# A change to a kernel

A Trainium2 kernel in raw Bass for eight cores. Each change is traced through the code before it is run; then its result is given, and at the end why.

## The inputs

From the reference program:

~~~python
kernel_name = 'mk_prb_d2_jaxref_r4_139f95'
~~~

The reference program's inputs, by name, type and shape, before any split over the cores:

~~~text
L0_attn_x: float32 [4, 1024, 256]
L0_attn_W_qkv: float32 [256, 768]
L0_attn_b_qkv: float32 [768]
L0_attn_W_out: float32 [256, 256]
L0_attn_b_out: float32 [256]
L0_ffn_Wq: float32 [256, 256]
L0_ffn_routers: float32 [255, 256]
L0_ffn_leaf_keys: float32 [256, 256]
L0_ffn_leaf_values: float32 [256, 256]
L0_ffn_Wout_w: float32 [256, 256]
L0_ffn_Wout_b: float32 [256]
L1_attn_W_kqv: float32 [256, 768]
L1_attn_b_kqv: float32 [768]
L1_attn_W_o: float32 [256, 256]
L1_attn_b_o: float32 [256]
L1_ffn_router_w: float32 [256, 8]
L1_ffn_gate_w: float32 [8, 256, 256]
L1_ffn_up_w: float32 [8, 256, 256]
L1_ffn_down_w: float32 [8, 256, 256]
L1_ffn_shared_gate_w: float32 [256, 512]
L1_ffn_shared_up_w: float32 [256, 512]
L1_ffn_shared_down_w: float32 [512, 256]
~~~

## The kernel

This version passes the check below. Parts that the changes do not touch are left out, as marked.

~~~python
from contextlib import ExitStack
import concourse.bass as bass
from concourse import mybir
F32 = mybir.dt.float32
BF16 = mybir.dt.bfloat16
F32R = mybir.dt.float32r
ACT = mybir.ActivationFunctionType
ALU = mybir.AluOpType
AX = mybir.AxisListType
P = 128
B, T, D = 4, 1024, 256
CORES = 8
PER_SEQ = CORES // B
TB = T // P
OWN = TB // PER_SEQ
C = OWN * P
KD = D // P
H, DK = 16, 16
NODE, DEPTH = 255, 8
E, ES = 8, 2
EA = E + ES
FF = 256
EPS = 1e-5
SCALE = 1.0 / DK ** 0.5
NEG = -1.0e30
LOWEST = -3.0e38
G4 = 4
NG = H // G4
RUNS = [(3, 0, 0), (2, 0, 1), (1, 0, 2)]
PART_AT = ((0, 1, 2), (2, 1, 0))
ROWS = sum(n for n, _, _ in RUNS) * DK
MAXR = 3
TG = 8
GT = P // TG
Q4 = 4
UT = P // Q4
CH = 2
NCH = TB // CH
CT_ = CH * P
ROWS_0 = ROWS + TG
MX = GT * MAXR
ROWS_1 = ROWS + MAXR + OWN
KQ_UNITS = [(0, 0), (2, 0), (0, 1), (1, 0), (3, 0), (1, 1)]
A_UNITS = [(hh, i, part) for hh in range(G4) for i in range(OWN) for part in range((2 * (i + 1) * P + C - 1) // C)]
NU = len(A_UNITS)
NQ = 2 * EA
SHARED = 2 * ES
D_LAG = 3
WW = 3
NHS, NHR = 3, 3
GU = 3
ACC, CTX_BANK = 3, 5
OUT_BANK = 6
BANKS_ALONE, BANKS_BESIDE, BANKS_LAST, BANKS_END = (4, 5, 6, 7, 0, 1, 2, 3), (5, 6, 7), (4, 6, 7), (4,)
class Steps:
    def __init__(self, eng, sem):
        self.eng, self.sem, self.n = eng, sem, 0
    def did(self, instruction):
        instruction.then_inc(self.sem, 1)
        self.n += 1
        self.eng.wait_ge(self.sem, self.n)
def spread(main, other):
    merged, k = [], 0
    for i, item in enumerate(main):
        merged += [item] * (item is not None)
        upto = len(other) * (i + 1) // len(main)
        merged += other[k:upto]
        k = upto
    return merged
def key_tile(j):
    return 2 * (j % OWN) + j // OWN
def a_width(i, part):
    return min(C, 2 * (i + 1) * P - part * C)
def slot(i):
    order = []
    def of(kind, j, quads=False):
        if 0 <= j < TB:
            order.extend([(kind, 0, Q4 * j + b) for b in range(Q4)] if quads else [(kind, 0, j)])
    chunk = i // CH + (2 if i % CH else 1)
    odd, even = ((i % CH == p) * (chunk < NCH) for p in (1, 0))
    tiles, sides = range(CH * chunk, CH * (chunk + 1)), (2 * chunk, 2 * chunk + 1)
    of("max0", i, True)
    of("norm1", i - 3)
    of("neg0", i)
    of("exp0", i - 1, True)
    order += [("norm0", 0, j) for j in tiles] * odd
    of("ctx0", i - 2)
    of("leafT0", i - 1)
    of("llow0", i - 1)
    order += [("qk0", 0, u) for u in sides] * even
    of("clow0", i - 2)
    if i + 1 >= TB - CH:
        of("stack0", i + 1)
    of("vg0", i + 1)
    of("turn1", i - 3)
    order += [("turn0", 0, j) for j in tiles] * odd
    of("pv0", i - 1)
    of("cload0", i - 1)
    order += [("split0", 0, u) for u in sides] * even + [("low0", 0, j) for j in tiles] * odd
    of("low1", i - 3)
    of("out0", i - 2)
    of("add0", i - 2)
    of("negT0", i)
    of("stats1", i - 2)
    of("tree0", i + 1)
    of("vload0", i + 1)
    if CH <= i + CH < TB - CH:
        of("stack0", i + CH)
    return order
def expert_order():
    order = []
    for q in range(NQ + D_LAG):
        for e, lag in (("G", 0), ("X", 1), ("U", 0), ("D", D_LAG), ("M", 0)):
            if 0 <= q - lag < NQ:
                order.append((e, 0, q - lag))
        if q in (0, 1):
            order.append((("route", "routeT")[q], 0, 0))
        n, odd = divmod(q - D_LAG - 1 + 2 * WW, 2)
        if not odd and WW <= n < EA:
            order += [("WH", 0, n), ("WL", 0, n)]
        elif odd and WW <= n + 1 and n + 2 < EA:
            order.append(("wload", 0, n + 2))
    return order + [("YE", 0, 0)]
def keys_order():
    order = [e for u in range(len(KQ_UNITS)) for e in [("KQ", 0, u)] + [("KS", 0, u - 1)] * (u > 0)]
    order += [("V", 0, 0), ("KS", 0, len(KQ_UNITS) - 1)]
    return order + [("V", 0, j) for j in range(1, TB)]
def find_max(g):
    order, of_head = [], NU // G4
    for u in range(NU):
        hh, k = divmod(u, of_head)
        order.append(("A", g, u))
        if k == 2 and hh > 0:
            order.append(("NT", g, hh - 1))
        if k == of_head - 1:
            order.append(("N", g, hh))
    return order + [("NT", g, G4 - 1)]
LEAD = 8
OUTPUT = [[("O1", 0, 0), ("O2", 0, 0)], [], [("O3", 0, 0)], [("O4", 0, n) for n in range(OWN)]]
LOAD = (45, 45, 36, 36, 25, 25, 15, 15)
def attention_order():
    steps = [(g, t) for g in range(NG) for t in range(TB)]
    maxima = [e for g in range(1, NG) for e in find_max(g)]
    per_group, at = len(maxima) // (NG - 1), LEAD
    order, end = [("S0", 0, 0), ("S1", 0, 0)] + [("YT", 0, j) for j in range(OWN)], []
    for k, (g, t) in enumerate(steps):
        upto = min(len(maxima), LEAD + per_group * g + per_group * sum(LOAD[:t + 1]) // sum(LOAD))
        found, at = maxima[at:upto], max(at, upto)
        cut = [len(found) * m // 4 for m in range(5)]
        main = [(e, *steps[k + 1]) for e in ("S0", "S1") if k + 1 < len(steps)] + [("PV", g, t)]
        to = order if g < NG - 1 else end
        for m in range(4):
            to += found[cut[m]:cut[m + 1]] + main[m:m + 1]
        if t == 1 and g > 0:
            to.append(("CT", g - 1, 0))
        if t == TB - 1:
            to.append(("CE", g, 0))
        if g == NG - 1 and 2 <= t < 2 + len(OUTPUT):
            to += OUTPUT[t - 2]
    end += [("CT", NG - 1, 0), ("O1", 0, 1), ("O2", 0, 1), ("O3", 0, 1)] + [("O4", 0, OWN + n) for n in range(OWN)]
    return order, end
def orders():
    first = range(CH)
    enter = lambda tiles: [(e, 0, j) for e in ("norm0", "turn0") for j in tiles]
    low = lambda tiles: [("low0", 0, j) for j in tiles]
    alone = enter(first) + [("weights0", 0, 0)] + low(first) + [("weights0", 0, 1)]
    alone += [("qk0", 0, 0), ("qk0", 0, 1), ("split0", 0, 0), ("split0", 0, 1), ("weights0", 0, 2)] + [("stack0", 0, j) for j in first]
    alone += [("vg0", 0, 0), ("tree0", 0, 0), ("vload0", 0, 0), ("stats0", 0, 1)] + enter(range(CH, 2 * CH)) + low(range(CH, 2 * CH))
    for i in range(OWN + 2):
        alone += slot(i) + ([("wload0", 0, 0)], [], [("wload", 0, 0)], [("wload", 0, 1)], [], [])[i]
        if i >= WW:
            n = i - WW
            alone += [("wload", 0, n + 1)] * (n > 0) + [("WH", 0, n), ("WL", 0, n)]
    alone.insert(alone.index(("exp0", 0, Q4)), ("weights0", 0, 3))
    rest = [e for i in range(OWN + 2, TB + 3) for event in slot(i)
            for e in [event] + [None] * (3 if i > TB and event[0] in ("ctx0", "clow0", "add0", "norm1", "turn1") else 0)]
    cut = rest.index(("low1", 0, OWN - 1)) + 7
    alone += rest[:cut] + [("logits", 0, 0)]
    beside = rest[cut:]
    experts, end = expert_order(), 5
    lead = find_max(1)[:LEAD]
    beside = spread(beside + keys_order() + find_max(0), experts[:-end]) + spread(lead, experts[-end:])
    return alone, beside, *attention_order()
ALONE, BESIDE, LAST, END = orders()
ORDER = ALONE + BESIDE + LAST + END
LAST_READ = {"turn0": "xlow_ready", "qk0": "qk_whole", "vg0": "tanh_done", "max0": "m0_maxed", "negT0": "nr0_ready",
             "exp0": "e0_ready", "pv0": "c0_evac", "leafT0": "llow_ready", "out0": "x2_done",
             "turn1": "blow_ready1", "logits": "lg_evac", "routeT": "cmbT_ready", "KQ": "kq_evac", "V": "v_evac",
             "A": "a_maxed", "NT": "nr_ready", "YT": "y_added", "CT": "cn_done", "O1": "wolow_ready"}
PER_GROUP = {"A": NU, "NT": G4, "CT": 1}
KEPT = {("G", 0, 0): [0], ("U", 0, 0): [1], ("G", 0, 1): [2], ("D", 0, 0): range(ACC, ACC + KD), ("PV", 0, 0): [CTX_BANK],
        ("O3", 0, 0): [OUT_BANK, OUT_BANK + 1]}
def share_banks():
    bank, before, last = {}, {}, {}
    for part, ring in ((ALONE, BANKS_ALONE), (BESIDE, BANKS_BESIDE), (LAST, BANKS_LAST), (END, BANKS_END)):
        turn = 0
        for event in part:
            if event[0] in LAST_READ:
                bank[event] = ring[turn % len(ring)]
                turn += 1
                before[event] = [last[bank[event]]] if bank[event] in last else []
                last[bank[event]] = event
            elif event in KEPT:
                before[event] = [last[n] for n in KEPT[event] if n in last]
    return bank, before
BANK, BANK_BEFORE = share_banks()
def build(nc, x, rows, w_qkv, b_qkv, w_out, b_out0, wq, routersT, leafT, woutT, wout_b, w_kqv, b_kqv, b_cols, w_o,
          b_o, router_w, w_gate, w_up, w_down, out):
    ctx = ExitStack()
    with ctx:
        def sb(name, shape, dt=F32):
            return ctx.enter_context(nc.sbuf_tensor(name, shape, dt))
# ... lines 213 to 241 left out
        LG = sb("LG", [P, OWN, E])
        LP = sb("LP", [P, OWN, E])
        CMB = sb("CMB", [P, OWN, E])
# ... lines 245 to 248 left out
        AREA = 40224
        base = nc.sbuf_base
        arena = sb("arena", [P, AREA])
        free, pieces = [0], []
        def take(shape, dt=F32, rows=P):
            words = 1
            for n in shape:
                words *= n
            if dt == BF16:
                words //= 2
            pieces.append(nc.alloc_sbuf_tensor_at(f"piece{len(pieces)}", [rows, *shape], dt, offset=base + 4 * free[0]))
            free[0] += (words + 7) // 8 * 8
            assert free[0] <= AREA, free[0]
            return pieces[-1][(slice(None),) * (1 + len(shape))]
        w0_r = take([2, KD, 3 * D], F32R)
        rq_r, wout_r, lw_r = (take([2, KD, D], F32R) for _ in range(3))
        KS0, QS0 = [take([CH, Q4, H, UT], BF16)], [take([CH, Q4, H, UT], BF16)]
        XF0 = [take([CH, Q4, KD, UT]) for _ in range(2)]
        parts0 = [take([CH, Q4, 3, KD, UT], BF16) for _ in range(2)]
        V0 = [take([GT, 32]) for _ in range(2)]
        nrT = [take([P], BF16) for _ in range(2)]
        Vt = [take([H, DK]) for _ in range(2)]
# ... lines 271 to 278 left out
        experts_at = free[0]
        free[0] = 0
        partsK = take([KD, 3, T], BF16)
        partsQ = take([KD, 3, C], BF16)
        KS = [take([G4, T], BF16) for _ in range(2)]
        QS = [take([G4, C], BF16) for _ in range(2)]
        vaug = take([TB, H, 32])
        XF = [take([C]) for _ in range(2)]
        assert free[0] <= experts_at
        free[0] = experts_at
# ... lines 289 to 295 left out
        HS = [take([C]) for _ in range(NHS)]
        HR = [take([2, C], F32R) for _ in range(NHR)]
        end_at = free[0]
        free[0] = staging_at
        wout_s, wo_s = (take([KD, D]) for _ in range(2))
        wq_s, rT_s, lT_s, wwT_s = (take([KD, D]) for _ in range(4))
        w0_s = take([KD, 3 * D])
        free[0] = end_at - KD * 3 * D
        w1_s = take([KD, 3 * D])
        free[0] = experts_at + (WW - 1) * 2 * KD * 3 * FF
        braw = take([5 * D], rows=1)
        blow = take([4 * D], F32R, rows=1)
        free[0] = hidden_at
        KS0.append(take([CH, Q4, H, UT], BF16))
        QS0.append(take([CH, Q4, H, UT], BF16))
        assert free[0] <= end_at - KD * 3 * D
        free[0] = experts_at
        KS += [take([G4, T], BF16) for _ in range(2)]
        QS += [take([G4, C], BF16) for _ in range(2)]
        PT = [take([G4, C]) for _ in range(2)]
        ctxN = take([OWN, D])
        CA = take([C])
        cT = [take([2, C], F32R) for _ in range(KD)]
        YT = take([KD, C])
        assert free[0] <= end_at
        PS = ctx.enter_context(nc.psum_tensor("PS", [P, 8, C], F32))
        scr_rows = nc.dram_tensor("scr_rows", rows.shape, BF16).ap()
        scr_qk0 = nc.dram_tensor("scr_qk0", (NCH, 2, CH, Q4, 3, DK, H // KD, KD, UT), BF16).ap()
        scr_v0 = nc.dram_tensor("scr_v0", (TB, H, TG, GT, DK), F32).ap()
        scr_c0 = nc.dram_tensor("scr_c0", (TB, Q4, 2 * KD, DK // KD, H, P // Q4), F32).ap()
        scr_k = nc.dram_tensor("scr_k", (KD, 3, DK, H // KD, T), BF16).ap()
        scr_q = nc.dram_tensor("scr_q", (KD, 3, DK, H // KD, C), BF16).ap()
        scr_cmb = nc.dram_tensor("scr_cmb", (E, C), F32).ap()
        scr_own = nc.dram_tensor("scr_own", (2, TG, UT), BF16).ap()
# ... lines 330 to 335 left out
        s = {name: ctx.enter_context(nc.semaphore(name)) for name in (
            "folds_loaded bcols_loaded x0_loaded x1_loaded others_loaded w0_loaded wv_loaded w_loaded rows_stored own_stored "
            "own_loaded rows_copied1 rows_copied2 const_done zeros_ready pick_ready fold_done high_done low_done "
            "rest_done brow_loaded bsum_ready blow_ready bias_ready consts_ready ones_ready raw0 raw1 ehigh_done elow_done "
            "d_step p_step "
            "var_ready rstd_ready xn_ready xT_done xhigh_ready xlow_ready qk_done qk_whole qk_evac split_ready "
            "partsq_stored partsk_stored stacked0 stacked1 stacked2 stacked3 stacked4 stacked5 stacked6 stacked7 proj_done v0_ready tanh_done gate_ready "
# ... lines 343 to 356 left out
        def bank_reads(event):
            return [(s[LAST_READ[kind]], g * PER_GROUP.get(kind, 0) + n + 1) for kind, g, n in BANK_BEFORE.get(event, ())]
        def buffer0(j):
            return 1 if j // CH == 1 else 0
        LAST_IN_PLACE = {j: max((b for b in range(j) if (buffer0(b), b % CH) == (buffer0(j), j % CH)), default=None) for j in range(TB)}
        STACK_DMAS = 2 * len(RUNS)
        def tokens(j, n=P):
            return slice(j % OWN * P, j % OWN * P + n)
        def quad_columns(stack_, rows_, u, c):
            j, b = divmod(u, Q4)
            return stack_[buffer0(j)][0:rows_, j % CH, c, :, :].rearrange("p h (t b) -> p b (h t)", b=Q4)[:, b, :]
        def key_columns(part, half_):
            return part.rearrange("p (s c t) -> p s c t", c=2, t=P)[:, :, half_, :]
# ... lines 370 to 377 left out
        def _(sp):
# ... lines 379 to 381 left out
            def load_expert(e):
                if e >= 2:
                    sp.wait_ge(s["elow_done"], e - 1)
                for o, w in enumerate((w_gate, w_up, w_down)):
                    sp.dma_start(raw[e % 2][:, :, o * FF:(o + 1) * FF], wv(w[e])).then_inc(raw_loaded[e % 2], 16)
            def load_runs(dst, keys, part, sem):
                at = 0
                for n, q_part, k_part in RUNS:
                    sp.dma_start(dst[at * DK:(at + n) * DK, :, :], part(k_part if keys else q_part, n)).then_inc(sem, 16)
                    at += n
            def copy_rows(j, sem):
                for stack_ in (QS0, KS0):
                    place, first = (stack_[b][ROWS:ROWS_0, k, :, :, :].rearrange("p c h t -> p (c h t)")
                                    for b, k in ((buffer0(j), j % CH), (0, 0)))
                    sp.dma_start(place, first).then_inc(sem, 16)
            sp.dma_start(xs[:, 0:CH, :], xv[:, 0:CH, :]).then_inc(s["x0_loaded"], 16)
            sp.dma_start(w0_s[:, :, 0:2 * D], wv(w_qkv)[:, :, 0:2 * D]).then_inc(s["w0_loaded"], 16)
# ... lines 399 to 401 left out
            for dst, src in ((wq_s, wq), (rT_s, routersT), (lT_s, leafT), (wwT_s, woutT)):
                sp.dma_start(dst, wv(src)).then_inc(s["folds_loaded"], 16)
            for o, src in ((BV0, row(b_qkv)[:, 2 * D:3 * D]), (BOUT, row(b_out0)), (4 * D, row(wout_b)),
                           (BV, row(b_kqv)[:, 2 * D:3 * D]), (BO, row(b_o))):
                sp.dma_start(braw[:, o:o + D], src).then_inc(s["brow_loaded"], 16)
            sp.wait_ge(s["own_stored"], 2 * 16)
            for stack_, src in ((QS0, rows_q0), (KS0, rows_k0)):
                to = stack_[0][ROWS:ROWS_0, 0, :, :, :].rearrange("p c h t -> p (c h) t")
                sp.dma_start(to, src.unsqueeze(1).to_broadcast([TG, Q4 * H, UT])).then_inc(s["own_loaded"], 16)
            sp.dma_start(xs[:, OWN:TB, :], xv[:, OWN:TB, :]).then_inc(s["others_loaded"], 16)
            for kind, g, n in ORDER:
                if kind == "split0":
                    ch, side = divmod(n, 2)
                    sp.wait_ge(s["split_ready"], n + 1)
                    sp.dma_start(scr_qk0[ch, side].rearrange("j c a d h b t -> (d h) (j c a) (b t)"),
                                 parts0[side].rearrange("p j c a b t -> p (j c a) (b t)")).then_inc(s[("partsq_stored", "partsk_stored")[side]], 16)
                elif kind == "stack0":
                    ch, j = divmod(n, CH)
                    buf = buffer0(n)
                    sp.wait_ge(s["partsq_stored"], 16 * (ch + 1))
                    sp.wait_ge(s["partsk_stored"], 16 * (ch + 1))
                    if ch == 1:
                        sp.wait_ge(s["low_done"], 2)
                    elif ch > 1:
                        sp.wait_ge(s["e0_scored"], Q4 * (LAST_IN_PLACE[n] + 1))
                    for dst, side in ((KS0[buf], 1), (QS0[buf], 0)):
# ... lines 428 to 430 left out
                        sp.wait_ge(s["own_loaded"], 2 * 16)
                        copy_rows(1, s["rows_copied1"])
                    elif n == 1:
                        sp.wait_ge(s["low_done"], 2)
                        for to in range(CH, 2 * CH):
                            copy_rows(to, s["rows_copied2"])
                elif kind == "vg0":
                    sp.wait_ge(s["v0_ready"], n + 1)
                    sp.dma_start(scr_v0[n].rearrange("g t c d -> (t c) g d"), Vt[n % 2]).then_inc(v0_stored[n % 2], 16)
                elif kind == "vload0":
                    sp.wait_ge(s["ones_ready"], 2)
                    sp.wait_ge(v0_stored[n % 2], 16 * (n // 2 + 1))
                    if n >= 2:
# ... lines 444 to 464 left out
                elif kind == "KS" and n in (3, 4) or kind == "YE":
                    for g_ in {3: (0,), 4: (1,), 0: (2, 3)}[n]:
                        sp.wait_ge(s["parts_stored"], 32 * (1 if g_ < 2 else 2))
                        if g_ == 0:
                            sp.wait_ge(s["rows_stored"], 16)
# ... lines 470 to 482 left out
        def _(pool):
            G = nc.gpsimd
            step = Steps(pool, s["p_step"])
            for side in range(2):
                own = flat_in[side * K0 + MAXR * P:(side + 1) * K0].rearrange("(r t g) -> r t g", t=TG, g=GT)
                G.dma_start(scr_own[side].rearrange("r (t b) -> r t b", b=Q4), own[:, :, 0:Q4]).then_inc(s["own_stored"], 16)
            G.dma_start(scr_rows, rows).then_inc(s["rows_stored"], 16)
            G.memset(one[:, :], 1.0)
            step.did(G.memset(half[:, :], -0.5))
            def power(at, n, count):
                pool.wait_ge(s["var_ready"], count)
                G.tensor_tensor(rstd[:, at:at + n], var[:, at:at + n], half[:, 0:n], ALU.pow).then_inc(s["rstd_ready"], 1)
            step.did(G.memset(ident[:, :], 0.0))
            step.did(G.affine_select(out=ident[:, :], in_=ident[:, :], compare_op=ALU.not_equal, fill=1.0,
                                     base=0, pattern=[[-1, P]], channel_multiplier=1))
            G.tensor_scalar(ones_r[:, :], ident[:, :], 0.0, 1.0, ALU.mult, ALU.add).then_inc(s["consts_ready"], 1)
            G.memset(bias_r[:, :].bitcast(F32), 0.0).then_inc(s["zeros_ready"], 1)
            power(0, CH, 1)
            pool.wait_ge(s["blow_ready"], 1)
            G.dma_start(bias_r[1:2, :], blow.bitcast(F32)).then_inc(s["bias_ready"], 16)
            for i in range(2):
                G.memset(V0[i][:, :, DK:32], 1.0).then_inc(s["ones_ready"], 1)
            power(CH, CH, 2)
            step.did(G.memset(mask_q[:, :], 0.0))
            step.did(G.memset(mask_k[:, :], 0.0))
            step.did(G.affine_select(out=mask_q[:, :], in_=mask_q[:, :], compare_op=ALU.is_ge, fill=NEG,
                                     base=0, pattern=[[-1, P]], channel_multiplier=1))
            step.did(G.affine_select(out=mask_k[:, :], in_=mask_k[:, :], compare_op=ALU.is_ge, fill=NEG,
                                     base=0, pattern=[[1, P]], channel_multiplier=-1))
            G.tensor_scalar(identb[:, :], ident[:, :], 1.0, None, ALU.mult).then_inc(s["const_done"], 1)
            pool.wait_ge(s["const_done"], 1)
            step.did(G.memset(pick[:, :], 1.0))
# ... lines 515 to 565 left out
        def _(dve):
            V = nc.vector
            step = Steps(dve, s["d_step"])
            def low(to, whole, high):
                return V.tensor_tensor(to, whole, high.bitcast(F32), ALU.subtract)
            def variances(tile0, at, n):
                for j in range(n):
                    i = V.bn_stats(st[:, at + j, :], xs[:, tile0 + j, :])
                step.did(i)
                for j in range(n):
                    i = V.bn_aggr(mv[:, at + j, :], st[:, at + j, :])
                step.did(i)
                V.tensor_scalar(var[:, at:at + n], mv[:, at:at + n, 1], EPS, None, ALU.add).then_inc(s["var_ready"], 1)
# ... lines 579 to 583 left out
            def normed(to, j, at):
                return V.tensor_scalar(to, xs[:, j, :], mv[:, at:at + 1, 0], rstd[:, at:at + 1], ALU.subtract, ALU.mult)
            def negated_parts(nm_, rest, to):
                step.did(V.tensor_scalar(to[0], nm_, -1.0, None, ALU.mult))
                step.did(V.scalar_tensor_tensor(rest, nm_, -1.0, to[0], ALU.mult, ALU.subtract))
                step.did(V.tensor_copy(to[1], rest))
                return V.tensor_tensor(to[2], rest, to[1], ALU.subtract)
# ... lines 591 to 607 left out
            for kind, g, n in ORDER:
# ... lines 609 to 617 left out
                elif kind == "low0":
                    dve.wait_ge(s["xhigh_ready"], n + 1)
                    low(xb[:, n // OWN, 1, :, tokens(n)], in_blocks(PS[:, BANK["turn0", 0, n], 0:D]),
                        xb[:, n // OWN, 0, :, tokens(n)]).then_inc(s["xlow_ready"], 1)
                elif kind == "split0":
                    side = n % 2
                    dve.wait_ge(s["qk_evac"], n + 1)
                    to = [parts0[side][:, :, :, PART_AT[side][p], :, :].rearrange("p j c k t -> p (j c) (k t)") for p in range(3)]
                    whole = XF0[side].rearrange("p j c k t -> p (j c) (k t)")
                    step.did(V.tensor_tensor(whole, whole, to[0], ALU.subtract))
                    step.did(V.tensor_copy(to[1], whole))
                    V.tensor_tensor(to[2], whole, to[1], ALU.subtract).then_inc(s["split_ready"], 1)
                elif kind == "weights0" and n == 0:
                    dve.wait_ge(s["high_done"], 1)
                    low(w0_r[:, 1, :, 0:2 * D], w0_s[:, :, 0:2 * D], w0_r[:, 0, :, 0:2 * D]).then_inc(s["low_done"], 1)
                    dve.wait_ge(s["x1_loaded"], 16)
                    variances(CH, CH, CH)
                elif kind == "weights0" and n == 1:
                    dve.wait_ge(s["brow_loaded"], 5 * 16)
                    V.tensor_tensor(braw[:, BOUT:BOUT + D], braw[:, BOUT:BOUT + D], braw[:, 4 * D:5 * D], ALU.add).then_inc(s["bsum_ready"], 1)
                    dve.wait_ge(s["high_done"], 2)
                    low(w0_r[:, 1, :, 2 * D:3 * D], w0_s[:, :, 2 * D:3 * D], w0_r[:, 0, :, 2 * D:3 * D])
                    dve.wait_ge(s["high_done"], 3)
                    low(blow, braw[:, 0:4 * D], bias_r[0:1, :]).then_inc(s["blow_ready"], 1)
                elif kind == "weights0" and n == 2:
                    dve.wait_ge(s["high_done"], 4)
                    low(rq_r[:, 1, :, :], PS[:, 0:2, 0:D], rq_r[:, 0, :, :])
                    low(lw_r[:, 1, :, :], PS[:, 2:4, 0:D], lw_r[:, 0, :, :]).then_inc(s["low_done"], 1)
                elif kind == "weights0":
                    for m, (r, w) in enumerate(((wout_r, wout_s), (w1_r[:, :, :, :], w1_s), (wo_r[:, :, :, :], wo_s),
                                                (rw_r[:, :, :, :], rw_s[:, :, :]))):
                        dve.wait_ge(s["high_done"], m + 5)
                        last = low(r[:, 1, :, :], w, r[:, 0, :, :])
                    last.then_inc(s["rest_done"], 1)
                elif kind == "max0":
                    j, b = divmod(n, Q4)
                    dve.wait_ge(s["m0_scored"], n + 1)
                    V.tensor_reduce(nm0[:, :].rearrange("p (c b) -> p c b", b=Q4)[:, :, b], in_quads(PS[:, BANK[event], :]),
                                    AX.X, ALU.max).then_inc(s["m0_maxed"], 1)
                elif kind == "neg0":
                    dve.wait_ge(s["m0_maxed"], Q4 * (n + 1))
                    if n >= 1:
                        dve.wait_ge(s["n0T_done"], n)
# ... lines 661 to 675 left out
                elif kind == "add0":
                    dve.wait_ge(s["out_done"], n + 1)
                    V.tensor_tensor(xs[:, n, :], PS[:, BANK["out0", 0, n], 0:D], xs[:, n, :], ALU.add).then_inc(s["x2_done"], 1)
                elif kind == "stats1":
                    dve.wait_ge(s["x2_done"], n + 1)
# ... lines 681 to 736 left out
                elif kind == "O2":
                    dve.wait_ge(s["wohigh_ready"], n + 1)
                    low(cT[n][:, 1, :], PS[:, BANK["O1", 0, n], :], cT[n][:, 0, :]).then_inc(s["wolow_ready"], 1)
                elif kind == "O4":
                    j = n % OWN
# ... lines 742 to 749 left out
        def _(act):
            A = nc.scalar
            def spread_weights(r):
                src = scr_cmb[r:r + 1, :].partition_broadcast(P).rearrange("p o t -> p (o t)")
                act.dma_start(cb[r % 2], src).then_inc(cb_loaded[r % 2], 16)
            act.wait_ge(s["w0_loaded"], 16)
            A.copy(w0_r[:, 0, :, 0:2 * D], w0_s[:, :, 0:2 * D]).then_inc(s["high_done"], 1)
            for kind, g, n in ORDER:
                event = (kind, g, n)
                if kind == "turn0":
                    act.wait_ge(s["xT_done"], n + 1)
                    A.copy(xb[:, n // OWN, 0, :, tokens(n)], in_blocks(PS[:, BANK[event], 0:D])).then_inc(s["xhigh_ready"], 1)
                elif kind == "qk0":
                    ch, side = divmod(n, 2)
                    act.wait_ge(s["qk_done"], n + 1)
                    if ch >= 1:
                        act.wait_ge(s[("partsq_stored", "partsk_stored")[side]], 16 * ch)
                    got = PS[:, BANK[event], :].rearrange("p (b j t) -> p b j t", b=KD, j=CH)
                    if n == 0:
                        act.wait_ge(s["bcols_loaded"], 16)
                    for b in range(KD):
                        for j in range(CH):
                            last = A.activation(XF0[side][:, j, :, b, :].rearrange("p c (t b) -> p c t b", b=Q4), token_order(got[:, b, j, :]),
                                                ACT.Identity, bias=bcols[:, KD * side + b:KD * side + b + 1])
                    last.then_inc(s["qk_whole"], 1)
                    act.wait_ge(s["qk_whole"], n + 1)
                    A.copy(parts0[side][:, :, :, PART_AT[side][0], :, :].rearrange("p j c k t -> p (j c) (k t)"),
                           XF0[side].rearrange("p j c k t -> p (j c) (k t)")).then_inc(s["qk_evac"], 1)
                elif kind == "weights0" and n == 1:
                    act.wait_ge(s["wv_loaded"], 16)
                    A.copy(w0_r[:, 0, :, 2 * D:3 * D], w0_s[:, :, 2 * D:3 * D]).then_inc(s["high_done"], 1)
                    act.wait_ge(s["bsum_ready"], 1)
                    act.wait_ge(s["zeros_ready"], 1)
                    A.copy(bias_r[0:1, :], braw[:, 0:4 * D]).then_inc(s["high_done"], 1)
                elif kind == "weights0" and n == 2:
                    act.wait_ge(s["fold_done"], 1)
                    A.copy(rq_r[:, 0, :, :], PS[:, 0:2, 0:D])
                    A.copy(lw_r[:, 0, :, :], PS[:, 2:4, 0:D]).then_inc(s["high_done"], 1)
                elif kind == "weights0" and n == 3:
                    act.wait_ge(s["w_loaded"], 4 * 16)
                    for r, w in ((wout_r, wout_s), (w1_r[:, :, :, :], w1_s), (wo_r[:, :, :, :], wo_s),
                                 (rw_r[:, :, :, :], rw_s[:, :, :])):
                        A.copy(r[:, 0, :, :], w).then_inc(s["high_done"], 1)
                elif kind == "vg0":
                    act.wait_ge(s["proj_done"], n + 1)
                    if n >= 2:
                        act.wait_ge(v0_stored[n % 2], 16 * (n // 2))
                    if n >= 1:
                        act.wait_ge(s["leaf_ready"], n)
                    A.copy(Vt[n % 2], PS[:, BANK[event], 0:D].rearrange("p (h d) -> p h d", d=DK)).then_inc(s["v0_ready"], 1)
                    A.activation(gates[:, 0:NODE], PS[:, BANK[event], D:D + NODE], ACT.Tanh, scale=0.5).then_inc(s["tanh_done"], 1)
                    act.wait_ge(s["tanh_done"], n + 1)
                    A.activation(gates[:, 0:NODE], gates[:, 0:NODE], ACT.Copy, scale=0.5, bias=0.5).then_inc(s["gate_ready"], 1)
                elif kind == "negT0":
                    act.wait_ge(s["n0T_done"], n + 1)
                    if n >= 2:
                        act.wait_ge(s["e0_scored"], Q4 * (n - 1))
                    A.copy(nrT[n % 2], PS[:, BANK[event], 0:P]).then_inc(s["nr0_ready"], 1)
                elif kind == "exp0":
                    j, b = divmod(n, Q4)
# ... lines 810 to 828 left out
                elif kind == "leafT0":
                    act.wait_ge(s["lT_done"], n + 1)
                    if n >= 2:
                        act.wait_ge(s["out_done"], n - 1)
                    A.copy(clT[n % 2][:, 0, KD:2 * KD, :], in_blocks(PS[:, BANK[event], 0:D])).then_inc(s["lhigh_ready"], 1)
                elif kind == "WH":
                    act.wait_ge(raw_loaded[n % 2], 48 * (n // 2 + 1))
                    if n == WW - 1:
                        act.wait_ge(s["bias_ready"], 16)
                    elif n >= WW:
                        act.wait_ge(s["y_done"], 2 * (n - WW) + 2)
                    A.copy(ww[n % WW][:, 0, :, :], raw[n % 2]).then_inc(s["ehigh_done"], 1)
                elif kind == "turn1":
                    act.wait_ge(s["lnT_done"], n + 1)
                    A.copy(xb[:, n // OWN, 0, :, tokens(n)], in_blocks(PS[:, BANK[event], 0:D])).then_inc(s["bhigh_ready"], 1)
                elif kind == "logits":
                    act.wait_ge(s["lg_done"], 1)
                    A.copy(LG[:, :, :], PS[:, BANK[event], 0:OWN * E].rearrange("p (j e) -> p j e", e=E)).then_inc(s["lg_evac"], 1)
                elif kind == "route":
                    act.wait_ge(s["lshifted"], 1)
# ... lines 849 to 861 left out
                elif kind == "X":
                    act.wait_ge(s["hf_ready"], n + 1)
                    if n >= NHR:
                        act.wait_ge(s["y_done"], n - NHR + 1)
                    A.copy(HR[n % NHR][:, 0, :], HS[n % NHS]).then_inc(s["hhigh_ready"], 1)
                    r = n // 2 - ES
                    if n % 2 == 1 and 0 <= r and r + 2 < E:
# ... lines 869 to 891 left out
                elif kind == "NT":
                    act.wait_ge(s["nsT_done"], g * G4 + n + 1)
                    A.copy(QS[g][ROWS:ROWS + MAXR, n, :], PS[ROWS:ROWS + MAXR, BANK[event], :]).then_inc(s["nr_ready"], 1)
                elif kind in ("S0", "S1"):
                    p, w = int(kind[1]), C - n // 2 * P
# ... lines 897 to 901 left out
                elif kind == "CE":
                    act.wait_ge(s["pv_done"], (g + 1) * TB)
                    if g > 0:
                        act.wait_ge(s["ctxT_done"], g)
                    A.copy(CA, PS[:, CTX_BANK, :]).then_inc(s["c_evac"], 1)
                elif kind == "O1":
                    act.wait_ge(s["woT_done"], n + 1)
                    A.copy(cT[n][:, 0, :], PS[:, BANK[event], :]).then_inc(s["wohigh_ready"], 1)
        @block.tensor
        def _(pe):
            M = nc.tensor
            def three(to, left, right, start, stop=True, blocks=range(KD)):
                passes = [(k, a, z) for k in blocks for a, z in ((0, 0), (0, 1), (1, 0))]
                for n, (k, a, z) in enumerate(passes):
                    last = M.matmul(to, left(a, k), right(z, k), start=start and n == 0, stop=stop and n + 1 == len(passes))
                return last
            def bias(to, at, n):
                M.matmul(to, ones_r[:, 0:P], bias_r[:, at:at + n], start=True, stop=False)
            pe.wait_ge(s["consts_ready"], 1)
            for kind, g, n in ORDER:
                event = (kind, g, n)
                for sem, count in bank_reads(event):
                    pe.wait_ge(sem, count)
                if kind == "weights0" and n == 2:
                    pe.wait_ge(s["folds_loaded"], 64)
                    for bank, left, right in ((0, wq_s, rT_s), (2, lT_s, wwT_s)):
                        for m in range(KD):
                            for k in range(KD):
                                last = M.matmul(PS[:, bank + m, 0:D], left[:, k, m * P:(m + 1) * P], right[:, k, :], start=k == 0, stop=k == KD - 1)
# ... lines 931 to 936 left out
                elif kind == "qk0":
                    ch, side = divmod(n, 2)
                    pe.wait_ge(s["xlow_ready"], CH * (ch + 1))
                    if n == 0:
                        pe.wait_ge(s["low_done"], 1)
                    t = tokens(CH * ch, CT_)
                    for b in range(KD):
                        to, o = PS[:, BANK[event], b * CT_:(b + 1) * CT_], side * D + b * P
                        last = three(to, lambda a, k: w0_r[:, a, k, o:o + P], lambda z, k: xb[:, CH * ch // OWN, z, k, t], True)
                    last.then_inc(s["qk_done"], 1)
                elif kind == "vg0":
                    if n == 0:
                        pe.wait_ge(s["low_done"], 2)
                        pe.wait_ge(s["bias_ready"], 16)
                    pe.wait_ge(s["xlow_ready"], n + 1)
                    tile = xb[:, n // OWN, :, :, tokens(n)]
                    bias(PS[:, BANK[event], 0:D], BV0, D)
                    three(PS[:, BANK[event], 0:D], lambda a, k: tile[:, a, k, :], lambda z, k: w0_r[:, z, k, 2 * D:3 * D], False)
                    three(PS[:, BANK[event], D:2 * D], lambda a, k: tile[:, a, k, :], lambda z, k: rq_r[:, z, k, :],
                          True).then_inc(s["proj_done"], 1)
                elif kind == "max0":
                    if n % Q4 == 0:
# ... lines 959 to 970 left out
                elif kind == "negT0":
# ... lines 972 to 974 left out
                    M.matmul(PS[:, BANK[event], 0:P], ns0[:, :], identb[:, :],
                             start=True, stop=True).then_inc(s["n0T_done"], 1)
                elif kind == "exp0":
                    j, b = divmod(n, Q4)
                    if b == 0:
                        pe.wait_ge(s["nr0_ready"], j + 1)
                    if n == 0:
                        pe.wait_ge(s["pick_ready"], 1)
# ... lines 983 to 1125 left out
def kernel(**inputs):
# ... lines 1127 to 1150 left out
    eights, tiles, pairs = np.arange(P) // GT, np.arange(T) // P, np.arange(C) // P
# ... lines 1152 to 1156 left out
    for core in range(CORES):
# ... lines 1158 to 1166 left out
    aps = [nc.dram_tensor(f"in_{k}", v.shape, mybir.dt.from_np(v.dtype), kind="ExternalInput").ap() for k, v in laid[0].items()]
    out = nc.dram_tensor("out_0", (C, D), F32, kind="ExternalOutput").ap()
# ... lines 1169 to 1171 left out
    for core in range(CORES):
# ... lines 1173 to 1176 left out
~~~

## The check

Each version is built for the chip and then run in the instruction-level simulator with its race detector on. The run must end, and the outputs must be finite and agree with the reference within bounds. A version can fail by a data race, a semaphore race, a deadlock, NaN or inf, wrong values, a read of memory that it has not written, or a refusal by the build. The simulator fills memory that was never written with NaN and refuses most reads of bytes that still belong to an earlier tile.

## Change 1, to the kernel above

~~~diff
--- before.py
+++ after.py
@@ -76,36 +76,36 @@
     def of(kind, j, quads=False):
         if 0 <= j < TB:
             order.extend([(kind, 0, Q4 * j + b) for b in range(Q4)] if quads else [(kind, 0, j)])
-    chunk = i // CH + (2 if i % CH else 1)
-    odd, even = ((i % CH == p) * (chunk < NCH) for p in (1, 0))
-    tiles, sides = range(CH * chunk, CH * (chunk + 1)), (2 * chunk, 2 * chunk + 1)
+    even = i % CH == 0
+    enter = [n for n in range(i + 2 * CH, i + 3 * CH) if even and n < TB]
+    side = [CH * ((i + 3) // CH) + even] * (0 < i and (i + 3) // CH < NCH)
+    if i + 1 >= 2 * CH or i == 0:
+        for n in (CH, CH + 1) if i == 0 else (i + 1,):
+            of("stack0", n)
     of("max0", i, True)
-    of("norm1", i - 3)
     of("neg0", i)
-    of("exp0", i - 1, True)
-    order += [("norm0", 0, j) for j in tiles] * odd
-    of("ctx0", i - 2)
-    of("leafT0", i - 1)
-    of("llow0", i - 1)
-    order += [("qk0", 0, u) for u in sides] * even
-    of("clow0", i - 2)
-    if i + 1 >= TB - CH:
-        of("stack0", i + 1)
+    of("leafT0", i)
+    order += [("qk0", 0, u) for u in side]
+    of("norm1", i - 2)
+    of("negT0", i)
+    of("llow0", i)
+    of("ctx0", i - 1)
     of("vg0", i + 1)
-    of("turn1", i - 3)
-    order += [("turn0", 0, j) for j in tiles] * odd
-    of("pv0", i - 1)
-    of("cload0", i - 1)
-    order += [("split0", 0, u) for u in sides] * even + [("low0", 0, j) for j in tiles] * odd
-    of("low1", i - 3)
-    of("out0", i - 2)
-    of("add0", i - 2)
-    of("negT0", i)
-    of("stats1", i - 2)
     of("tree0", i + 1)
+    of("turn1", i - 2)
+    of("low1", i - 2)
+    of("exp0", i, True)
+    of("clow0", i - 1)
     of("vload0", i + 1)
-    if CH <= i + CH < TB - CH:
-        of("stack0", i + CH)
+    order += [("split0", 0, u) for u in side]
+    of("out0", i - 1)
+    order += [("norm0", 0, n) for n in enter]
+    of("pv0", i)
+    of("cload0", i)
+    order += [("turn0", 0, n) for n in enter]
+    of("add0", i - 1)
+    of("stats1", i - 1)
+    order += [("low0", 0, n) for n in enter]
     return order
 def expert_order():
     order = []
@@ -163,18 +163,19 @@
     first = range(CH)
     enter = lambda tiles: [(e, 0, j) for e in ("norm0", "turn0") for j in tiles]
     low = lambda tiles: [("low0", 0, j) for j in tiles]
-    alone = enter(first) + [("weights0", 0, 0)] + low(first) + [("weights0", 0, 1)]
-    alone += [("qk0", 0, 0), ("qk0", 0, 1), ("split0", 0, 0), ("split0", 0, 1), ("weights0", 0, 2)] + [("stack0", 0, j) for j in first]
-    alone += [("vg0", 0, 0), ("tree0", 0, 0), ("vload0", 0, 0), ("stats0", 0, 1)] + enter(range(CH, 2 * CH)) + low(range(CH, 2 * CH))
-    for i in range(OWN + 2):
-        alone += slot(i) + ([("wload0", 0, 0)], [], [("wload", 0, 0)], [("wload", 0, 1)], [], [])[i]
-        if i >= WW:
-            n = i - WW
+    second = range(CH, 2 * CH)
+    alone = enter(first) + [("weights0", 0, 0)] + low(first) + [("qk0", 0, 0), ("qk0", 0, 1), ("split0", 0, 0), ("split0", 0, 1)]
+    alone += enter(second) + low(second) + [("weights0", 0, 1), ("qk0", 0, 2), ("qk0", 0, 3)] + [("stack0", 0, j) for j in first]
+    alone += [("split0", 0, 2), ("split0", 0, 3), ("fold", 0, 0), ("vg0", 0, 0), ("tree0", 0, 0), ("vload0", 0, 0), ("stats0", 0, 1)]
+    for i in range(OWN + 1):
+        alone += slot(i) + ([("wload0", 0, 0)], [("wload", 0, 0)], [("wload", 0, 1)], [], [])[i]
+        if i >= WW - 1:
+            n = i - WW + 1
             alone += [("wload", 0, n + 1)] * (n > 0) + [("WH", 0, n), ("WL", 0, n)]
-    alone.insert(alone.index(("exp0", 0, Q4)), ("weights0", 0, 3))
-    rest = [e for i in range(OWN + 2, TB + 3) for event in slot(i)
-            for e in [event] + [None] * (3 if i > TB and event[0] in ("ctx0", "clow0", "add0", "norm1", "turn1") else 0)]
-    cut = rest.index(("low1", 0, OWN - 1)) + 7
+    alone.insert(alone.index(("clow0", 0, 0)), ("weights0", 0, 3))
+    rest = [e for i in range(OWN + 1, TB + 2) for event in slot(i)
+            for e in [event] + [None] * (3 if i >= TB and event[0] in ("ctx0", "clow0", "add0", "norm1", "turn1") else 0)]
+    cut = rest.index(("low1", 0, OWN - 1)) + 1
     alone += rest[:cut] + [("logits", 0, 0)]
     beside = rest[cut:]
     experts, end = expert_order(), 5
@@ -183,7 +184,8 @@
     return alone, beside, *attention_order()
 ALONE, BESIDE, LAST, END = orders()
 ORDER = ALONE + BESIDE + LAST + END
-LAST_READ = {"turn0": "xlow_ready", "qk0": "qk_whole", "vg0": "tanh_done", "max0": "m0_maxed", "negT0": "nr0_ready",
+FOLDS = 4
+LAST_READ = {"fold": "folds_read", "turn0": "xlow_ready", "qk0": "qk_whole", "vg0": "tanh_done", "max0": "m0_maxed", "negT0": "nr0_ready",
              "exp0": "e0_ready", "pv0": "c0_evac", "leafT0": "llow_ready", "out0": "x2_done",
              "turn1": "blow_ready1", "logits": "lg_evac", "routeT": "cmbT_ready", "KQ": "kq_evac", "V": "v_evac",
              "A": "a_maxed", "NT": "nr_ready", "YT": "y_added", "CT": "cn_done", "O1": "wolow_ready"}
@@ -196,10 +198,12 @@
         turn = 0
         for event in part:
             if event[0] in LAST_READ:
-                bank[event] = ring[turn % len(ring)]
-                turn += 1
-                before[event] = [last[bank[event]]] if bank[event] in last else []
-                last[bank[event]] = event
+                taken = [ring[(turn + k) % len(ring)] for k in range(FOLDS if event[0] == "fold" else 1)]
+                turn += len(taken)
+                bank[event] = taken[0]
+                before[event] = [last[n] for n in taken if n in last]
+                last.update((n, event) for n in taken)
+                assert taken == list(range(taken[0], taken[0] + len(taken)))
             elif event in KEPT:
                 before[event] = [last[n] for n in KEPT[event] if n in last]
     return bank, before
@@ -264,7 +268,7 @@
         rq_r, wout_r, lw_r = (take([2, KD, D], F32R) for _ in range(3))
         KS0, QS0 = [take([CH, Q4, H, UT], BF16)], [take([CH, Q4, H, UT], BF16)]
         XF0 = [take([CH, Q4, KD, UT]) for _ in range(2)]
-        parts0 = [take([CH, Q4, 3, KD, UT], BF16) for _ in range(2)]
+        parts0 = [[take([CH, Q4, 3, KD, UT], BF16) for _ in range(2)]]
         V0 = [take([GT, 32]) for _ in range(2)]
         nrT = [take([P], BF16) for _ in range(2)]
         Vt = [take([H, DK]) for _ in range(2)]
@@ -305,6 +309,8 @@
         free[0] = experts_at + (WW - 1) * 2 * KD * 3 * FF
         braw = take([5 * D], rows=1)
         blow = take([4 * D], F32R, rows=1)
+        free[0] = experts_at
+        parts0.append([take([CH, Q4, 3, KD, UT], BF16) for _ in range(2)])
         free[0] = hidden_at
         KS0.append(take([CH, Q4, H, UT], BF16))
         QS0.append(take([CH, Q4, H, UT], BF16))
@@ -336,7 +342,7 @@
         s = {name: ctx.enter_context(nc.semaphore(name)) for name in (
             "folds_loaded bcols_loaded x0_loaded x1_loaded others_loaded w0_loaded wv_loaded w_loaded rows_stored own_stored "
             "own_loaded rows_copied1 rows_copied2 const_done zeros_ready pick_ready fold_done high_done low_done "
-            "rest_done brow_loaded bsum_ready blow_ready bias_ready consts_ready ones_ready raw0 raw1 ehigh_done elow_done "
+            "folds_read rest_done brow_loaded bsum_ready blow_ready bias_ready consts_ready ones_ready raw0 raw1 ehigh_done elow_done "
             "d_step p_step "
             "var_ready rstd_ready xn_ready xT_done xhigh_ready xlow_ready qk_done qk_whole qk_evac split_ready "
             "partsq_stored partsk_stored stacked0 stacked1 stacked2 stacked3 stacked4 stacked5 stacked6 stacked7 proj_done v0_ready tanh_done gate_ready "
@@ -414,14 +420,14 @@
                     ch, side = divmod(n, 2)
                     sp.wait_ge(s["split_ready"], n + 1)
                     sp.dma_start(scr_qk0[ch, side].rearrange("j c a d h b t -> (d h) (j c a) (b t)"),
-                                 parts0[side].rearrange("p j c a b t -> p (j c a) (b t)")).then_inc(s[("partsq_stored", "partsk_stored")[side]], 16)
+                                 parts0[ch == 1][side].rearrange("p j c a b t -> p (j c a) (b t)")).then_inc(s[("partsq_stored", "partsk_stored")[side]], 16)
                 elif kind == "stack0":
                     ch, j = divmod(n, CH)
                     buf = buffer0(n)
                     sp.wait_ge(s["partsq_stored"], 16 * (ch + 1))
                     sp.wait_ge(s["partsk_stored"], 16 * (ch + 1))
                     if ch == 1:
-                        sp.wait_ge(s["low_done"], 2)
+                        sp.wait_ge(s["folds_read"], 1)
                     elif ch > 1:
                         sp.wait_ge(s["e0_scored"], Q4 * (LAST_IN_PLACE[n] + 1))
                     for dst, side in ((KS0[buf], 1), (QS0[buf], 0)):
@@ -431,7 +437,7 @@
                         sp.wait_ge(s["own_loaded"], 2 * 16)
                         copy_rows(1, s["rows_copied1"])
                     elif n == 1:
-                        sp.wait_ge(s["low_done"], 2)
+                        sp.wait_ge(s["folds_read"], 1)
                         for to in range(CH, 2 * CH):
                             copy_rows(to, s["rows_copied2"])
                 elif kind == "vg0":
@@ -498,11 +504,11 @@
             G.tensor_scalar(ones_r[:, :], ident[:, :], 0.0, 1.0, ALU.mult, ALU.add).then_inc(s["consts_ready"], 1)
             G.memset(bias_r[:, :].bitcast(F32), 0.0).then_inc(s["zeros_ready"], 1)
             power(0, CH, 1)
+            power(CH, CH, 2)
             pool.wait_ge(s["blow_ready"], 1)
             G.dma_start(bias_r[1:2, :], blow.bitcast(F32)).then_inc(s["bias_ready"], 16)
             for i in range(2):
                 G.memset(V0[i][:, :, DK:32], 1.0).then_inc(s["ones_ready"], 1)
-            power(CH, CH, 2)
             step.did(G.memset(mask_q[:, :], 0.0))
             step.did(G.memset(mask_k[:, :], 0.0))
             step.did(G.affine_select(out=mask_q[:, :], in_=mask_q[:, :], compare_op=ALU.is_ge, fill=NEG,
@@ -620,9 +626,9 @@
                     low(xb[:, n // OWN, 1, :, tokens(n)], in_blocks(PS[:, BANK["turn0", 0, n], 0:D]),
                         xb[:, n // OWN, 0, :, tokens(n)]).then_inc(s["xlow_ready"], 1)
                 elif kind == "split0":
-                    side = n % 2
+                    ch, side = divmod(n, 2)
                     dve.wait_ge(s["qk_evac"], n + 1)
-                    to = [parts0[side][:, :, :, PART_AT[side][p], :, :].rearrange("p j c k t -> p (j c) (k t)") for p in range(3)]
+                    to = [parts0[ch == 1][side][:, :, :, PART_AT[side][p], :, :].rearrange("p j c k t -> p (j c) (k t)") for p in range(3)]
                     whole = XF0[side].rearrange("p j c k t -> p (j c) (k t)")
                     step.did(V.tensor_tensor(whole, whole, to[0], ALU.subtract))
                     step.did(V.tensor_copy(to[1], whole))
@@ -639,10 +645,11 @@
                     low(w0_r[:, 1, :, 2 * D:3 * D], w0_s[:, :, 2 * D:3 * D], w0_r[:, 0, :, 2 * D:3 * D])
                     dve.wait_ge(s["high_done"], 3)
                     low(blow, braw[:, 0:4 * D], bias_r[0:1, :]).then_inc(s["blow_ready"], 1)
-                elif kind == "weights0" and n == 2:
+                elif kind == "fold":
                     dve.wait_ge(s["high_done"], 4)
-                    low(rq_r[:, 1, :, :], PS[:, 0:2, 0:D], rq_r[:, 0, :, :])
-                    low(lw_r[:, 1, :, :], PS[:, 2:4, 0:D], lw_r[:, 0, :, :]).then_inc(s["low_done"], 1)
+                    at = BANK[event]
+                    low(rq_r[:, 1, :, :], PS[:, at:at + KD, 0:D], rq_r[:, 0, :, :])
+                    low(lw_r[:, 1, :, :], PS[:, at + KD:at + 2 * KD, 0:D], lw_r[:, 0, :, :]).then_inc(s["folds_read"], 1)
                 elif kind == "weights0":
                     for m, (r, w) in enumerate(((wout_r, wout_s), (w1_r[:, :, :, :], w1_s), (wo_r[:, :, :, :], wo_s),
                                                 (rw_r[:, :, :, :], rw_s[:, :, :]))):
@@ -762,8 +769,10 @@
                 elif kind == "qk0":
                     ch, side = divmod(n, 2)
                     act.wait_ge(s["qk_done"], n + 1)
-                    if ch >= 1:
+                    if ch >= 2:
                         act.wait_ge(s[("partsq_stored", "partsk_stored")[side]], 16 * ch)
+                    elif ch == 1:
+                        act.wait_ge(s["split_ready"], n - 1)
                     got = PS[:, BANK[event], :].rearrange("p (b j t) -> p b j t", b=KD, j=CH)
                     if n == 0:
                         act.wait_ge(s["bcols_loaded"], 16)
@@ -773,7 +782,7 @@
                                                 ACT.Identity, bias=bcols[:, KD * side + b:KD * side + b + 1])
                     last.then_inc(s["qk_whole"], 1)
                     act.wait_ge(s["qk_whole"], n + 1)
-                    A.copy(parts0[side][:, :, :, PART_AT[side][0], :, :].rearrange("p j c k t -> p (j c) (k t)"),
+                    A.copy(parts0[ch == 1][side][:, :, :, PART_AT[side][0], :, :].rearrange("p j c k t -> p (j c) (k t)"),
                            XF0[side].rearrange("p j c k t -> p (j c) (k t)")).then_inc(s["qk_evac"], 1)
                 elif kind == "weights0" and n == 1:
                     act.wait_ge(s["wv_loaded"], 16)
@@ -781,10 +790,11 @@
                     act.wait_ge(s["bsum_ready"], 1)
                     act.wait_ge(s["zeros_ready"], 1)
                     A.copy(bias_r[0:1, :], braw[:, 0:4 * D]).then_inc(s["high_done"], 1)
-                elif kind == "weights0" and n == 2:
+                elif kind == "fold":
                     act.wait_ge(s["fold_done"], 1)
-                    A.copy(rq_r[:, 0, :, :], PS[:, 0:2, 0:D])
-                    A.copy(lw_r[:, 0, :, :], PS[:, 2:4, 0:D]).then_inc(s["high_done"], 1)
+                    at = BANK[event]
+                    A.copy(rq_r[:, 0, :, :], PS[:, at:at + KD, 0:D])
+                    A.copy(lw_r[:, 0, :, :], PS[:, at + KD:at + 2 * KD, 0:D]).then_inc(s["high_done"], 1)
                 elif kind == "weights0" and n == 3:
                     act.wait_ge(s["w_loaded"], 4 * 16)
                     for r, w in ((wout_r, wout_s), (w1_r[:, :, :, :], w1_s), (wo_r[:, :, :, :], wo_s),
@@ -833,6 +843,9 @@
                     A.copy(clT[n % 2][:, 0, KD:2 * KD, :], in_blocks(PS[:, BANK[event], 0:D])).then_inc(s["lhigh_ready"], 1)
                 elif kind == "WH":
                     act.wait_ge(raw_loaded[n % 2], 48 * (n // 2 + 1))
+                    if n == 0:
+                        act.wait_ge(s["partsq_stored"], 2 * 16)
+                        act.wait_ge(s["partsk_stored"], 2 * 16)
                     if n == WW - 1:
                         act.wait_ge(s["bias_ready"], 16)
                     elif n >= WW:
@@ -922,9 +935,9 @@
                 event = (kind, g, n)
                 for sem, count in bank_reads(event):
                     pe.wait_ge(sem, count)
-                if kind == "weights0" and n == 2:
-                    pe.wait_ge(s["folds_loaded"], 64)
-                    for bank, left, right in ((0, wq_s, rT_s), (2, lT_s, wwT_s)):
+                if kind == "fold":
+                    pe.wait_ge(s["folds_loaded"], 4 * 16)
+                    for bank, left, right in ((BANK[event], wq_s, rT_s), (BANK[event] + KD, lT_s, wwT_s)):
                         for m in range(KD):
                             for k in range(KD):
                                 last = M.matmul(PS[:, bank + m, 0:D], left[:, k, m * P:(m + 1) * P], right[:, k, :], start=k == 0, stop=k == KD - 1)
@@ -946,7 +959,7 @@
                     last.then_inc(s["qk_done"], 1)
                 elif kind == "vg0":
                     if n == 0:
-                        pe.wait_ge(s["low_done"], 2)
+                        pe.wait_ge(s["folds_read"], 1)
                         pe.wait_ge(s["bias_ready"], 16)
                     pe.wait_ge(s["xlow_ready"], n + 1)
                     tile = xb[:, n // OWN, :, :, tokens(n)]
~~~

### Trace

1. The hunks in order, without judgement.
- `slot`: new event order. `exp0`, `leafT0`, `llow0`, `pv0` and `cload0` move to tile i; `ctx0`, `clow0`, `out0`, `add0` and `stats1` to i-1; `norm1`, `turn1` and `low1` to i-2. `qk0`/`split0` go one per slot.
- `orders`: chunk 1 enters early. `weights0` 1 moves, `weights0` 2 becomes `fold`, and the `weights0` 3, `wload`, `WH` and cut positions move.
- `LAST_READ` and `share_banks`: `fold` takes four ring banks, released by `folds_read`.
- `parts0`: two sets, the second at `experts_at`. Semaphore `folds_read` is added.
- SP: `parts0[ch == 1]`; `low_done >= 2` becomes `folds_read >= 1`.
- Pool: `power(CH, CH, 2)` moves ahead of the `blow_ready` wait.
- DVE: `split0` index, `fold` branch.
- ACT: `qk0` wait split by chunk, `fold` branch, `WH` 0 gains waits.
- PE: `fold` branch at `BANK[event]`; `vg0` 0 waits on `folds_read`.

2. `slot` by hand, with TB=8, CH=2, NCH=4.
- `enter`: i=0 gives 4,5; i=2 gives 6,7; i=4 gives none.
- `side`: i=1 gives 4, i=2 gives 5, i=3 gives 6, i=4 gives 7, i=5 none ((5+3)//2=4). With units 0..3 in `alone`, all eight occur once.
- `stack0`: slot 0 gives 2,3; slots 3..6 give 4..7; slot 7 asks for 8, dropped.
- `qk0` 4 waits `xlow_ready` 6, met by `low0` 4,5 in slot 0. `qk0` 6 waits 8, met in slot 2.
- The last slot is i=9, giving `norm1`, `turn1`, `low1` of 7. `pv0` 7 is in slot 7 and `out0` 7 in slot 8. No tile is lost.

3. Are stacks overwritten too early? `LAST_IN_PLACE` is 0, 1, 4, 5 for tiles 4, 5, 6, 7. `stack0` 4 (slot 3) waits `e0_scored` 4, from `exp0` of tile 0 in slot 0. `stack0` 6 (slot 5) waits 20, from tile 4 in slot 4. `stack0` 7 (slot 6) waits 24, from slot 5. The stores wanted (48 for chunk 2, 64 for chunk 3) come from splits in slots 1,2 and 3,4. Each wait points backwards in `ORDER`.

4. Does SP block itself around the fold? Its order is `split0` 0,1, `stack0` 0,1, `split0` 2,3. `stack0` 1 waits `folds_read >= 1`, while `fold` stands after `split0` 2,3 in `ORDER`. The increment needs PE (`folds_loaded` 64, issued by SP at the start), ACT and DVE. ACT passes `qk0` 2,3 on `act.wait_ge(s["split_ready"], n - 1)`, values 1 and 2, from DVE's `split0` 0,1. DVE's `split0` 2,3 waits only `qk_evac`. No printed wait in that chain needs SP to have moved, so SP is released.

5. With ACT no longer waiting for stores at chunk 1, could two DMAs in flight share `partsq_stored`? The Trainium skill's DMA page warns that two in-flight DMAs on one semaphore can let a wait pass early. SP issues `split0` 2 only after `stack0` 0 waited for 16 on both semaphores. Chunk 2's split needs `qk0` 4, and ACT waits 32 before that; SP also waited 32 at `stack0` 2. Chunk 3 needs ACT's wait for 48. At most one DMA is in flight per semaphore.

6. Buffers of `qk0`. `XF0[side]` is still single; chunk 1 overwrites it after `split_ready` 1 or 2, which the last reader of chunk 0 increments. Chunks 2 and 3 follow a store, which itself follows `split_ready`. `parts0[0]` is reused at chunk 2 after the count 32, covering chunk 0's read. Writer, splitter and DMA all use `ch == 1`, so the indices agree.

7. What else lives in `parts0[1]`? Each piece is 2·4·3·2·32 = 1536 bf16, 768 words, so two cover `experts_at` to +1536. `braw` starts at +(WW-1)·3072 = +6144, disjoint. That offset and the `WW - 1` wait on `bias_ready` point to `ww[0]` at `experts_at`, though the `ww` allocation and `staging_at` are left out. `WH` 0 is the writer, and the added waits for 32 on both stores precede it; ACT had met the same counts at `qk0` 4 and 5. The printed lines give no overlap with live staging.

8. Banks of `ALONE`: `turn0` 0,1 take 4,5; `qk0` 0,1 take 6,7; `turn0` 2,3 take 0,1; `qk0` 2,3 take 2,3. `turn` is then 8, so `fold` takes 4,5,6,7 and the consecutive assert holds. It waits on `xlow_ready` 1,2 and `qk_whole` 1,2. Then `vg0` 0 takes 0, `max0` 0..3 take 1..4, and the one on bank 4 waits `folds_read` 1. ACT copies banks 4..7 and DVE reads only after `high_done` 4, so no two engines share a bank.

9. Could a bank wait need a later event? Reads that finish in another event are `turn0`→`low0`, `leafT0`→`llow0`, `out0`→`add0`, `turn1`→`low1`. In the ring of eight, between `turn0` 4 and its `low0` only one more bank is taken. In `BESIDE`'s ring of three, `out0` to `add0` contains `pv0` and at most a `routeT`; `leafT0` to `llow0` contains `negT0` and at most a `routeT`. No bank comes round before its reader stands in the order. At the cut, after `low1` 3 in slot 5, `llow0` 5 and `add0` 3 are already past, so the `KEPT` events on banks 0..4 wait on earlier events.

10. Start of DVE and Pool. `norm0` 2,3 now precede `weights0` 1, which produces `blow_ready`. Had Pool kept `power(CH, CH, 2)` behind `blow_ready`, a cycle would exist; the move puts it first, and its `var_ready` 2 comes in `weights0` 0. `high_done` runs 1, then 2,3, then 4 at `fold`, then 5..8 at `weights0` 3; DVE's waits match.

11. Who covers removed `low_done` 2? `low_done` now reaches only 1. Printed waits for 2 are `stack0` twice and `vg0`, all replaced. `folds_read` rises after the `w0_r` V part and both folds on DVE's strict FIFO queue, so PE gets the same operands at `vg0` 0. A remaining wait for 2 in left-out lines (444 to 464, for `wload0`) cannot be seen.

12. Per-tile buffers. `leafT0` n reuses `clT[n%2]` after `out_done` n-1, that is `out0` n-2, in slot n-1. `nrT` waits `e0_scored` 4(n-1), slot n-2. `leafT0` i needs `tree0` i, slot i-1. `pv0` i needs `vload0` i, slot i-1. `norm1` n needs `stats1` n, slot n+1, before slot n+2. `turn1` 4 overwrites `xb` in slot 6, after `qk0` and `vg0` read it on PE. All point backwards.

13. Weights. `weights0` 3 sits before `clow0` 0 in slot 1, after `wload0` at the end of slot 0 and before `out0` 0. `wload` 0, 1 follow slots 1, 2; `WH` 0 follows slot 2; `wload` 2 waits `elow_done` 1 from `WL` 0. The relative order is as before, one slot earlier.

14. Weighing. Waits, counts and banks close on the printed lines. The riskiest new access is ACT's and DVE's write of `parts0[1]` in the expert region; `act.wait_ge(s["partsq_stored"], 2 * 16)` and its partner close the later side, and the earlier side rests on an unprinted layout. The forecast is that the version passes, with a leftover wait or overlap in unseen lines as the residual risk.

Verdict before the run: it passes the check (chance of passing: 80 in 100).

### Result

The version passed the check. It also gave the right result on a Trainium2 chip.

## Why change 1 passed

A near version failed with a data race:

~~~text
PsumBankConflict: PSUM bank conflict (core 0): PE WRITE(PS) and the earlier Activation READ(PS) both use PSUM bank 2, partitions 0-31, and nothing orders them: the earlier instruction is Activation instruction #21 and engine PE is only synchronized with Activation instructions through #15.
Prior Instruction I-1930 : ACT Activation out=[dt.float32@piece6_55_set+288:[[512, 128], [64, 4], [1, 32]]] in=[dt.float32@PS_set+1408:[[4096, 128], [4, 4], [16, 8], [1, 4]], dt.float32@bcols_set+1:[[8, 128], [1, 1]], 1, 0] func=ActivationFunctionType.Identity  update:S[qk_whole]++1
[cut]
~~~

From that version to this one (the hunks that bear on the fault; 5 others are left out):

~~~diff
--- before.py
+++ after.py
@@ -167,5 +167,5 @@
     alone = enter(first) + [("weights0", 0, 0)] + low(first) + [("qk0", 0, 0), ("qk0", 0, 1), ("split0", 0, 0), ("split0", 0, 1)]
     alone += enter(second) + low(second) + [("weights0", 0, 1), ("qk0", 0, 2), ("qk0", 0, 3)] + [("stack0", 0, j) for j in first]
-    alone += [("split0", 0, 2), ("split0", 0, 3), ("weights0", 0, 2), ("vg0", 0, 0), ("tree0", 0, 0), ("vload0", 0, 0), ("stats0", 0, 1)]
+    alone += [("split0", 0, 2), ("split0", 0, 3), ("fold", 0, 0), ("vg0", 0, 0), ("tree0", 0, 0), ("vload0", 0, 0), ("stats0", 0, 1)]
     for i in range(OWN + 1):
         alone += slot(i) + ([("wload0", 0, 0)], [("wload", 0, 0)], [("wload", 0, 1)], [], [])[i]
@@ -185,5 +185,6 @@
 ALONE, BESIDE, LAST, END = orders()
 ORDER = ALONE + BESIDE + LAST + END
-LAST_READ = {"turn0": "xlow_ready", "qk0": "qk_whole", "vg0": "tanh_done", "max0": "m0_maxed", "negT0": "nr0_ready",
+FOLDS = 4
+LAST_READ = {"fold": "folds_read", "turn0": "xlow_ready", "qk0": "qk_whole", "vg0": "tanh_done", "max0": "m0_maxed", "negT0": "nr0_ready",
              "exp0": "e0_ready", "pv0": "c0_evac", "leafT0": "llow_ready", "out0": "x2_done",
              "turn1": "blow_ready1", "logits": "lg_evac", "routeT": "cmbT_ready", "KQ": "kq_evac", "V": "v_evac",
@@ -198,8 +199,10 @@
         for event in part:
             if event[0] in LAST_READ:
-                bank[event] = ring[turn % len(ring)]
-                turn += 1
-                before[event] = [last[bank[event]]] if bank[event] in last else []
-                last[bank[event]] = event
+                taken = [ring[(turn + k) % len(ring)] for k in range(FOLDS if event[0] == "fold" else 1)]
+                turn += len(taken)
+                bank[event] = taken[0]
+                before[event] = [last[n] for n in taken if n in last]
+                last.update((n, event) for n in taken)
+                assert taken == list(range(taken[0], taken[0] + len(taken)))
             elif event in KEPT:
                 before[event] = [last[n] for n in KEPT[event] if n in last]
@@ -643,8 +646,9 @@
                     dve.wait_ge(s["high_done"], 3)
                     low(blow, braw[:, 0:4 * D], bias_r[0:1, :]).then_inc(s["blow_ready"], 1)
-                elif kind == "weights0" and n == 2:
+                elif kind == "fold":
                     dve.wait_ge(s["high_done"], 4)
-                    low(rq_r[:, 1, :, :], PS[:, 0:2, 0:D], rq_r[:, 0, :, :])
-                    low(lw_r[:, 1, :, :], PS[:, 2:4, 0:D], lw_r[:, 0, :, :]).then_inc(s["low_done"], 1)
+                    at = BANK[event]
+                    low(rq_r[:, 1, :, :], PS[:, at:at + KD, 0:D], rq_r[:, 0, :, :])
+                    low(lw_r[:, 1, :, :], PS[:, at + KD:at + 2 * KD, 0:D], lw_r[:, 0, :, :]).then_inc(s["folds_read"], 1)
                 elif kind == "weights0":
                     for m, (r, w) in enumerate(((wout_r, wout_s), (w1_r[:, :, :, :], w1_s), (wo_r[:, :, :, :], wo_s),
@@ -787,8 +791,9 @@
                     act.wait_ge(s["zeros_ready"], 1)
                     A.copy(bias_r[0:1, :], braw[:, 0:4 * D]).then_inc(s["high_done"], 1)
-                elif kind == "weights0" and n == 2:
+                elif kind == "fold":
                     act.wait_ge(s["fold_done"], 1)
-                    A.copy(rq_r[:, 0, :, :], PS[:, 0:2, 0:D])
-                    A.copy(lw_r[:, 0, :, :], PS[:, 2:4, 0:D]).then_inc(s["high_done"], 1)
+                    at = BANK[event]
+                    A.copy(rq_r[:, 0, :, :], PS[:, at:at + KD, 0:D])
+                    A.copy(lw_r[:, 0, :, :], PS[:, at + KD:at + 2 * KD, 0:D]).then_inc(s["high_done"], 1)
                 elif kind == "weights0" and n == 3:
                     act.wait_ge(s["w_loaded"], 4 * 16)
@@ -931,7 +936,7 @@
                 for sem, count in bank_reads(event):
                     pe.wait_ge(sem, count)
-                if kind == "weights0" and n == 2:
-                    pe.wait_ge(s["folds_loaded"], 64)
-                    for bank, left, right in ((0, wq_s, rT_s), (2, lT_s, wwT_s)):
+                if kind == "fold":
+                    pe.wait_ge(s["folds_loaded"], 4 * 16)
+                    for bank, left, right in ((BANK[event], wq_s, rT_s), (BANK[event] + KD, lT_s, wwT_s)):
                         for m in range(KD):
                             for k in range(KD):
~~~

The near version broke at the fold's PSUM output. Chunk 1's `qk0` units now come before it. From `BANKS_ALONE`, `turn0` 0,1 take banks 4,5, `qk0` 0,1 take 6,7, `turn0` 2,3 take 0,1 and `qk0` 2,3 take 2,3.

The near version kept `("weights0", 0, 2)` on fixed banks `(0, wq_s, rT_s), (2, lT_s, wwT_s)`. That event was in neither `LAST_READ` nor `KEPT`, so `bank_reads` gave PE no wait. The message names bank 2 and a read at `PS_set+1408`. Since 1408 = 2·512 + 256 + 128, this is `qk0` 2, b = 1, j = 1, its last activation. Counting ACT's printed instructions makes it #21. #15 is `turn0` 3's copy, which PE covers through `xlow_ready`.

Here `"fold": "folds_read"` enters `LAST_READ`, and `taken` reserves banks 4 to 7. `before[event] = [last[n] for n in taken if n in last]` makes PE wait for `xlow_ready` 1,2 and `qk_whole` 1,2. `max0` 3, next on bank 4, waits for `folds_read`.

The original kernel could use banks 0 to 3 unguarded because only banks 4 to 7 had been taken by then.

The deciding rule, that two engines' accesses to one bank and partitions must be ordered, comes from the message and the Trainium skill's PSUM page.

The trace in hindsight. Step 8 decided it: it recomputed the ring, found the fold on banks 4 to 7 and listed its four waits. It did not say that the old fixed banks 0 to 3 would meet `qk0` 2,3.

Step 13 is false for one event: "The relative order is as before, one slot earlier" lists `wload0`, which stays at the end of slot 0; `wload` 0,1 move from after slots 2,3 to after slots 1,2, and `WH` 0 from after slot 3 to after slot 2. Step 9's list of reads that finish in another event leaves out `O1`→`O2` (`wolow_ready`), whose place in `LAST` and `END` the change does not touch. The other steps' numbers recount correctly.

Step 7 rested on the left-out `ww` and `staging_at` layout, and step 11 on lines 444 to 464. The pass settles both doubts for the simulator; the chip result was right too.

To carry over. When events are reordered around a step that writes fixed PSUM banks outside the bank allocator, recompute which events hold those banks just before it, and find the wait that PE makes on their last reader.
